# A change to a kernel

A Trainium2 kernel in raw Bass. Each change is traced through the code before it is run; then its result is given, and at the end why.

## The inputs

From the reference program:

~~~python
kernel_name = 'mk_vit_tower_d2_tok_img256_r4_c4d653'
~~~

The reference program's inputs, by name, type and shape:

~~~text
x: float32 [128, 1, 64, 64]
L0_tok_W: float32 [7, 64]
L0_tok_b: float32 [64]
L0_attn_Wk: float32 [64, 64]
L0_attn_bk: float32 [64]
L0_attn_Wq: float32 [64, 64]
L0_attn_bq: float32 [64]
L0_attn_Wv: float32 [64, 64]
L0_attn_bv: float32 [64]
L0_attn_Wr: float32 [64, 64]
L0_attn_br: float32 [64]
L0_ffn_gate_w: float32 [64, 16]
L0_ffn_gate_b: float32 [16]
L0_ffn_w1: float32 [16, 64, 128]
L0_ffn_w2: float32 [16, 64, 128]
L0_ffn_w3: float32 [16, 128, 64]
L1_attn_wqv_w: float32 [1536, 64]
L1_attn_wqv_b: float32 [1536]
L1_attn_wk: float32 [8, 64]
L1_attn_fanin_w: float32 [64, 64]
L1_attn_fanin_b: float32 [64]
L1_ffn_route_id: int32 [64]
L1_ffn_Wi: float32 [128, 64]
L1_ffn_bi: float32 [128]
L1_ffn_Wr: float32 [2, 16, 128, 128]
L1_ffn_br: float32 [2, 16, 128]
L1_ffn_Ws: float32 [2, 1, 128, 128]
L1_ffn_bs: float32 [2, 1, 128]
L1_ffn_Wo: float32 [64, 128]
L1_ffn_bo: float32 [64]
~~~

## The kernel

This version passes the check below. Parts that the changes do not touch are left out, as marked.

~~~python
from contextlib import ExitStack
import numpy as np
import concourse.bass as bass
from concourse import mybir
F32 = mybir.dt.float32
F16 = mybir.dt.float16
I32 = mybir.dt.int32
ALU = mybir.AluOpType
ACT = mybir.ActivationFunctionType
AX = mybir.AxisListType
P = 128
IMGS = 128
S = 64
D = 64
PAIRS = IMGS // 2
HEADS = 8
EXPERTS = 16
HID = 128
EPS = 1e-5
G4 = PAIRS // 4
# ... lines 21 to 25 left out
W_SCALE = 64.0
LO_SCALE = 2048.0
KA = 96
QK = HEADS * D
# ... lines 30 to 35 left out
def resize_rows(n, to=8):
    scale = n / to
# ... lines 38 to 77 left out
def build(nc, a, out, scratch):
    with ExitStack() as ctx:
# ... lines 80 to 84 left out
        xn = sb("xn", [P, PAIRS + 8, D])
        big = sb("big", [P, PAIRS * D])
        big2 = sb("big2", [P, 2 * EXPERTS * (HID + 1)])
        ident = sb("ident", [P, P])
        stat = sb("stat", [P, 6, PAIRS])
# ... lines 90 to 121 left out
        gst = sb("gst", [P, 7, 4])
        disp = sb("disp", [P, 2, 4, 8, EXPERTS])
        gT = sb("gT", [P, 2, 512])
        eye2 = sb("eye2", [P, D])
        yw = sb("yw", [P, 2, 512])
        hid = absd0[:, 0:2048].rearrange("p (a n) -> p a n", a=4)
        silu = absd0[:, 2048:3072].rearrange("p (a n) -> p a n", a=2)
        acc = absd0[:, 4096:5120].rearrange("p (a n) -> p a n", a=2)
        wqv = sb("wqv", [KA, 3 * QK])
        fan = sb("fan", [KA, D])
        wk_diag = sb("wk_diag", [KA, HEADS, D])
        pick = sb("pick", [P, 8, P], F16)
        neg_eye = sb("neg_eye", [P, P], F16)
# ... lines 135 to 137 left out
        xs1 = sb("xs1", [P, 2 * D])
        xT1 = sb("xT1", [KA, 2, P])
        xTq = sb("xTq", [KA, P])
        qk = sb("qk", [P, 2, 2, QK], F16)
# ... lines 142 to 150 left out
        attk = sb("attk", [P, HEADS, S])
        attq = sb("attq", [P, 4, P])
        vf = sb("vf", [P, 2, 2, 4, D])
# ... lines 154 to 157 left out
        wc = big2[:, 0:2 * EXPERTS * (HID + 1)].rearrange("p (l e n) -> p l e n", l=2, e=EXPERTS)
        ws = sb("ws", [HID, 2, HID + 1])
# ... lines 160 to 167 left out
        ps = [pp[:, i, :] for i in range(8)]
        x_in = [sem(f"x_in{k}") for k in range(4)]
        tok_in = sem("tok_in")
        attn_in = sem("attn_in")
# ... lines 172 to 180 left out
        ln_step = [sem(f"ln_step{k}") for k in range(4)]
        ln_sd = [sem(f"ln_sd{k}") for k in range(4)]
        xn_ready = [sem(f"xn_ready{k}") for k in range(4)]
        h_ready = [sem(f"h_ready{k}") for k in range(4)]
        x_all = big2[:, 0:PAIRS * D].rearrange("p (n j) -> p n j", j=64)
# ... lines 186 to 192 stand in the diff
            "out_ps", "out_sb")}
        moe_in = sem("moe_in")
        w12_in = sem("w12_in")
        w12_ready = sem("w12_ready")
        pads = sem("pads")
        C = {n: sem("c_" + n) for n in (
            "xs", "xT_ps", "xT_sb", "xh", "xl", "logit_ps", "logit_sb", "gate", "gap", "tanh", "disp",
            "gT_ps", "gT", "gb0", "gb1", "gb2", "gb3", "h1_ps", "h2_ps", "silu", "hid", "y_ps", "yw", "acc", "fin_ps", "sum", "eye2")}
        l1_in = sem("l1_in")
        X = {n: sem("d_" + n) for n in (
            "xs", "wk_in", "consts", "xT_ps", "xT_sb", "xTq", "q_ps", "k_ps", "qlo_ps", "klo_ps", "half", "tb0", "tb1",
            "diffD", "diffA", "red", "abs", "tree", "pooled", "e_ps", "esum", "et_ps", "etaken", "spread0", "spread1", "exp", "zr", "attk", "attq_ps", "attq",
            "o_ps", "tanh", "y", "yT_ps", "yT", "fan_ps", "hx", "sum", "vb_ps", "vb", "vf_ps", "vf")}
        mlp_in = sem("mlp_in")
        wc_ready = sem("wc_ready")
# ... lines 208 to 210 left out
        def layernorm_dve(dve, k):
            step = ln_step[k]
            total, mean, var, sd, r, t = (stat[:, n, :] for n in range(6))
            x = xn[:, 0:PAIRS, :]
            sq = big[:].rearrange("p (n d) -> p n d", d=D)
            dve.tensor_reduce(total, h[:], AX.X, ALU.add).then_inc(step, 1)
            dve.wait_ge(step, 1)
            dve.tensor_scalar(mean, total, 1.0 / D, None, ALU.mult).then_inc(step, 1)
            dve.wait_ge(step, 2)
            dve.tensor_tensor(x, h[:], mean.unsqueeze(2).to_broadcast([P, PAIRS, D]), ALU.subtract).then_inc(step, 1)
            dve.wait_ge(step, 3)
            dve.tensor_tensor(sq, x, x, ALU.mult).then_inc(step, 1)
            dve.wait_ge(step, 4)
            dve.tensor_reduce(total, sq, AX.X, ALU.add).then_inc(step, 1)
            dve.wait_ge(step, 5)
            dve.tensor_scalar(var, total, 1.0 / D, EPS, ALU.mult, ALU.add).then_inc(step, 1)
            dve.wait_ge(ln_sd[k], 1)
            dve.reciprocal(r, sd).then_inc(step, 1)
            dve.wait_ge(step, 7)
            dve.tensor_tensor(t, r, r, ALU.mult).then_inc(step, 1)
            dve.wait_ge(step, 8)
            dve.tensor_tensor(t, t, var, ALU.mult).then_inc(step, 1)
            dve.wait_ge(step, 9)
            dve.tensor_scalar(t, t, -0.5, 1.5, ALU.mult, ALU.add).then_inc(step, 1)
            dve.wait_ge(step, 10)
            dve.tensor_tensor(r, r, t, ALU.mult).then_inc(step, 1)
            dve.wait_ge(step, 11)
            dve.tensor_tensor(x, x, r.unsqueeze(2).to_broadcast([P, PAIRS, D]), ALU.mult).then_inc(xn_ready[k], 1)
# ... lines 239 to 244 stand in the diff
            at = slice(size * c, size * c + size)
            total, mean, var, sd, r, t = (stat[:, k, at] for k in range(6))
            x = xn[:, at, :]
            wide = [P, size, D]
            dve.wait_ge(X["sum"], size * c + size)
            dve.tensor_reduce(total, h[:, at, :], AX.X, ALU.add).then_inc(step, 1)
            dve.wait_ge(step, n + 1)
            dve.tensor_scalar(mean, total, 1.0 / D, None, ALU.mult).then_inc(step, 1)
            dve.wait_ge(step, n + 2)
            dve.tensor_tensor(x, h[:, at, :], mean.unsqueeze(2).to_broadcast(wide), ALU.subtract).then_inc(step, 1)
# ... lines 255 to 271 left out
            dve.tensor_tensor(r, r, t, ALU.mult).then_inc(step, 1)
            yield
            dve.wait_ge(step, n + 11)
            dve.tensor_tensor(x, x, r.unsqueeze(2).to_broadcast(wide), ALU.mult).then_inc(xn_ready[3], 1)
            yield
        def select_weights(eng, g, js, done):
            if g >= 3:
                eng.wait_ge(M["h2"], 4 * (g - 2))
            for j in js:
                r = eng.value_load(route[0:1, 4 * g + j:4 * g + j + 1], min_val=0, max_val=EXPERTS - 1)
                op = eng.tensor_copy(wsel[g % 3][:, :, j, :].unsqueeze(2), wc[:, :, bass.ds(r, 1), :])
            op.then_inc(M[done], 1)
# ... lines 284 to 290 stand in the diff
        w12_f = big2[:, 0:PAIRS * D].rearrange("p (w e n) -> p w e n", w=2, e=EXPERTS)
        @block.sync
        def _(sp):
            for k in range(4):
                sp.dma_start(x_all[:, 16 * k:16 * k + 16, :], a["x_rows"][:, 16 * k:16 * k + 16, :]).then_inc(x_in[k], 16)
            sp.dma_start(ident[:], a["c_ident"]).then_inc(attn_in, 16)
            sp.dma_start(same_head[:], a["c_head"]).then_inc(attn_in, 16)
            sp.wait_ge(zeroed, 1)
            for b in range(2):
                at = slice(64 * b, 64 * b + 64)
                sp.dma_start(wk_bd[at, at], a["wk0_t"]).then_inc(attn_in, 16)
                sp.dma_start(wqv_bd[at, 0, at], a["wq0_t"]).then_inc(attn_in, 16)
                sp.dma_start(wqv_bd[at, 1, at], a["wv0_t"]).then_inc(attn_in, 16)
                sp.dma_start(wr_bd[at, at], a["wr0_t"]).then_inc(attn_in, 16)
                sp.dma_start(bk2[at, :], a["L0_attn_bk"].unsqueeze(1)).then_inc(attn_in, 16)
# ... lines 306 to 311 stand in the diff
                sp.dma_start(rows[u], tok_rows[:, u, :]).then_inc(tok_out, 16)
            sp.wait_ge(tok_out, 16 * 8)
            sp.dma_start(h[:], scratch.rearrange("(n m) d -> m n d", m=P)).then_inc(h_in, 16)
            sp.wait_ge(rowed_ps, 4)
# ... lines 316 to 330 stand in the diff
            sp.dma_start(wi[0:D, :], a["wi_t"]).then_inc(mlp_in, 16)
            sp.dma_start(wi[D:D + 1, :], a["L1_ffn_bi"].unsqueeze(0)).then_inc(mlp_in, 16)
            sp.wait_ge(w12_ready, 2)
            sp.dma_start(wc, a["wrb_t"]).then_inc(mlp_in, 16)
# ... lines 335 to 340 stand in the diff
                    if not (first and k < 4):
                        sp.wait_ge(C["yw"], 8 * g + k - 3)
                    sp.dma_start(gB[0:64, k % 4, :],
# ... lines 344 to 355 stand in the diff
                for kind in range(2):
                    for part in range(2):
                        if b == 0:
                            sp.wait_ge(X["half"], 4 * p + 2 * kind + part + 1)
                        for half in range(2):
                            src = qk[64 * b + 32 * half:64 * b + 32 * half + 32, kind, part, :]
                            to = slice(64 * kind + 32 * part, 64 * kind + 32 * part + 32)
                            dst = blocks[to, b, :, half, :] if kind == 0 else blocks[to, b, half, :, :]
                            sp.dma_start(dst, src.unsqueeze(1).to_broadcast([32, 2, QK])).then_inc(X[f"tb{b}"], 16)
            def spread(p, odd, b, j, first):
                if j == 0:
                    sp.wait_ge(X["red"], ND * (2 * p + b) + 8)
                else:
                    sp.wait_ge(X["red"], ND * (2 * p + b + 1))
                    sp.wait_ge(X["pooled"], 2 * p + b + 1)
                    sp.wait_ge(X["etaken"], p + 1)
                if not first:
# ... lines 373 to 380 stand in the diff
                    for j in range(2):
                        for b in range(2):
# ... lines 383 to 392 stand in the diff
                    pair(2 * i + odd, odd, 4, bass.ds(2 * i + odd + 2, 1))
            for j in range(2):
                for b in range(2):
                    spread(PAIRS - 1, 1, b, j, False)
            sp.wait_ge(X["tb0"], FILL * (PAIRS + 1))
            sp.wait_ge(X["xs"], 16 * (PAIRS + 2))
            for g in range(G4):
# ... lines 400 to 402 left out
            sp.wait_ge(M["out"], 16 * G4)
        @block.tensor
        def _(pe):
# ... lines 406 to 512 left out
            def moe_weights(g, b):
                pe.wait_ge(C["disp"], 3 * g + 3)
                for j in range(4):
                    mm = pe.transpose(ps[7][:, P * j:P * j + P], disp[:, b, j, :, :].rearrange("p c e -> p (c e)"), ident[:])
                mm.then_inc(C["gT_ps"], 1)
            def moe_down(n, k, first):
                pe.wait_ge(C["hid"], 2 * n + 2)
                if not first:
                    pe.wait_ge(C["yw"], n - 1)
# ... lines 522 to 525 left out
            def moe_sum(g, b, turned):
                pe.wait_ge(C["acc"], 7 * (g + 1))
                pe.wait_ge(C["xT_sb"], turned)
                pe.wait_ge(C["xh"], turned)
                pe.wait_ge(C["xl"], turned)
# ... lines 531 to 537 stand in the diff
                    n = 8 * g + k
                    for e in range(2):
                        if not (first and k == 0):
                            pe.wait_ge(C["silu"], 2 * n + e - 1)
                        pe.matmul(ps[e], w12_hi[:, 0, 2 * k + e, :], x2[:, b, :], start=True, stop=False)
                        pe.matmul(ps[e], w12_lo[:, 0, 2 * k + e, :], x2[:, b, :], start=False, stop=True).then_inc(C["h1_ps"], 1)
                        if not (first and k == 0):
                            pe.wait_ge(C["hid"], 2 * n + e - 1)
                        pe.matmul(ps[2 + e], w12_hi[:, 1, 2 * k + e, :], x2[:, b, :], start=True, stop=False)
# ... lines 547 to 552 stand in the diff
                        moe_turn(g + 1)
                    if k == 2:
                        pe.wait_ge(C["gT"], g + 1)
                        moe_gate(g + 1)
                        if not first:
                            moe_sum(g - 1, 1 - b, g + 2)
                    if k == 7:
                        moe_weights(g + 1, 1 - b)
            moe_turn(0)
            moe_gate(0)
# ... lines 563 to 596 stand in the diff
                    pe.wait_ge(X["attq"], p - 1)
                pe.matmul(ps[6], xT1[:, odd, :], wqv[:, 2 * QK:3 * QK], start=True, stop=True).then_inc(X["vb_ps"], 1)
            def values_f(p, odd):
                pe.wait_ge(X["vb"], p + 1)
                for image in range(2):
                    for half in range(2):
                        w = wqv[:, QK:2 * QK].rearrange("k (n o d) -> k n o d", o=2, d=D)[:, :, half, :]
# ... lines 604 to 606 left out
            def turn_attn(p):
                pe.wait_ge(X["attk"], p + 1)
# ... lines 609 to 685 left out
            def pair(q, odd, at):
# ... lines 687 to 717 left out
                if at >= 1:
# ... lines 719 to 729 stand in the diff
                for odd in range(2):
                    pair(2 * i + odd, odd, 4)
            last = PAIRS - 1
# ... lines 733 to 736 left out
            pe.wait_ge(X["sum"], last - 1)
            sum_e(last, False, False)
            turn_e(last)
            pe.wait_ge(X["etaken"], PAIRS)
# ... lines 741 to 806 left out
        def _(act):
# ... lines 808 to 838 left out
            for g in range(G8):
# ... lines 840 to 842 left out
                for b in range(2):
                    half = slice(64 * b, 64 * b + 64)
# ... lines 845 to 860 left out
            def moe_x(g, b):
                act.wait_ge(C["xT_ps"], g + 1)
                act.wait_ge(C["logit_ps"], g)
                nc.scalar.copy(xT4[0:D, :], ps[6][0:D, :]).then_inc(C["xT_sb"], 1)
                nc.scalar.copy(x2[0:D, b, :], ps[6][0:D, :]).then_inc(C["xh"], 1)
            def moe_weights(g, b, at):
                act.wait_ge(C["gT_ps"], g + 1)
                if at >= 1:
                    act.wait_ge(C["yw"], 8 * (g - 1))
                nc.scalar.copy(gT[:, b, :], ps[7]).then_inc(C["gT"], 1)
            def spread_gates(g, b, k, first):
                if not (first and k < 4):
# ... lines 873 to 908 stand in the diff
                for image in range(2):
                    at = slice(64 * image, 64 * image + 64)
                    nc.scalar.copy(xTq[0:D, at].rearrange("d (i x t) -> d x i t", i=2, x=4),
                                   ps[7][0:D, at].rearrange("d (x i t) -> d x i t", x=4, i=2)).then_inc(X["xTq"], 1)
            def high_q(p, first):
                act.wait_ge(X["q_ps"], p + 1)
                if not first:
                    act.wait_ge(X["tb0"], FILL * p)
                    act.wait_ge(X["tb1"], FILL * p)
                nc.scalar.activation(qk[:, 0, 0, :], ps[6], ACT.Copy, scale=1.0 / LO_SCALE).then_inc(X["half"], 1)
            def high_k(p):
                act.wait_ge(X["k_ps"], p + 1)
                nc.scalar.activation(qk[:, 1, 0, :], ps[6], ACT.Copy, scale=1.0 / LO_SCALE).then_inc(X["half"], 1)
# ... lines 922 to 927 stand in the diff
                    act.wait_ge(X["o_ps"], p - 1)
                nc.scalar.copy(vb[:, odd].rearrange("p h d -> p (h d)"), ps[6]).then_inc(X["vb"], 1)
            def values_f(p, odd):
                act.wait_ge(X["vf_ps"], p + 1)
                nc.scalar.copy(vf[:, odd].rearrange("p i n d -> p (i n d)"), ps[6]).then_inc(X["vf"], 1)
# ... lines 933 to 977 left out
            def pair(q, odd, at):
# ... lines 979 to 1015 left out
                    exponentials(q - 1, 2, at == 1)
# ... lines 1017 to 1028 stand in the diff
                for odd in range(2):
                    pair(2 * i + odd, odd, 4)
            last = PAIRS - 1
# ... lines 1032 to 1036 left out
            def root(c):
                act.wait_ge(ln_step[3], 11 * c + 6)
# ... lines 1039 to 1076 left out
        def _(dve):
# ... lines 1078 to 1086 left out
            for t in (xT4[D:D + 1, :], xT1[D:D + 1], xTq[D:D + 1, :], yT[D:D + 1, :], xT5[D:D + 1]):
                dve.memset(t, 1.0).then_inc(pads, 1)
            for half in range(2):
                at = slice(64 * half, 64 * half + 64)
                for b in range(2):
                    dve.memset(pair_ones[at, b, 2 * b + half:2 * b + half + 1], 1.0)
# ... lines 1093 to 1096 left out
            for u in range(8):
                dve.wait_ge(tok_ps, u + 1)
# ... lines 1099 to 1104 stand in the diff
            dve.wait_ge(w12_ready, 1)
            dve.scalar_tensor_tensor(out=w12_lo[:].rearrange("p w e n -> p (w e n)"), in0=big2[:, 0:PAIRS * D], scalar=W_SCALE,
                                     in1=w12_hi[:].rearrange("p w e n -> p (w e n)"), op0=ALU.mult,
                                     op1=ALU.subtract).then_inc(w12_ready, 1)
            dve.wait_ge(attn_in, ATTN_IN)
            dve.tensor_tensor(eye2[:], ident[:, 0:D], ident[:, D:P], ALU.add).then_inc(C["eye2"], 1)
# ... lines 1111 to 1174 left out
            def gating(g, b):
                m1, m2, r1, r2 = (gst[:, n, :] for n in range(4))
                gap, th = gst[:, 4, :], gst[:, 5, :]
# ... lines 1178 to 1184 left out
                def wide(v):
# ... lines 1186 to 1199 left out
                dve.tensor_tensor(gap, m2, m1, ALU.subtract).then_inc(C["gap"], 1)
# ... lines 1201 to 1218 left out
            def weigh(g, b, k, at):
                dve.wait_ge(C["y_ps"], 8 * g + k + 1)
                dve.wait_ge(C[f"gb{k % 4}"], 32 * (2 * g + k // 4 + 1))
                if k == 0:
                    if at >= 2:
                        dve.wait_ge(C["fin_ps"], g - 1)
                    out = acc[:, b, :]
                else:
                    if not (at == 0 and k < 3):
                        dve.wait_ge(C["acc"], 7 * g + k - 2 if k > 2 else 7 * g)
                    out = yw[:, k % 2, :]
                dve.tensor_tensor(out, ps[4 + k % 2], gB[:, k % 4, :], ALU.mult).then_inc(C["yw"], 1)
            def add_up(g, at):
# ... lines 1232 to 1238 stand in the diff
                    for e in range(2):
                        dve.wait_ge(C["h2_ps"], 2 * n + e + 1)
                        dve.wait_ge(C["silu"], 2 * n + e + 1)
                        if not (at == 0 and k < 2):
                            dve.wait_ge(C["y_ps"], n - 1)
                        dve.scalar_tensor_tensor(out=hid[:, 2 * (k % 2) + e, :], in0=ps[2 + e], scalar=1.0 / W_SCALE,
                                                 in1=silu[:, e, :], op0=ALU.mult, op1=ALU.mult).then_inc(C["hid"], 1)
                        if gates is not None and k >= 3:
# ... lines 1247 to 1282 stand in the diff
                dve.reciprocal(zst[:, 1, :], zst[:, 0, :]).then_inc(X["zr"], 1)
            def gated(p):
                dve.wait_ge(X["tanh"], p + 1)
                dve.wait_ge(X["o_ps"], p + 1)
                dve.scalar_tensor_tensor(out=osb[:, 1, 0, :], in0=osb[:, 0, 0, :], scalar=1.0, in1=ps[7][:, P:P + D],
                                         op0=ALU.add, op1=ALU.mult).then_inc(X["y"], 1)
            def finish(p, slot):
                dve.wait_ge(X["fan_ps"], p + 1)
                dve.tensor_tensor(h[:, slot, :], ps[7][:, 192:256].unsqueeze(1), h[:, slot, :], ALU.add).then_inc(X["sum"], 1)
# ... lines 1292 to 1297 left out
            def pair(q, odd, slot, at):
                for b in range(2):
                    if at >= 2:
                        dve.wait_ge(X[f"spread{b}"], SPREAD * (q - 1))
                    for d in range(ND):
                        reduce(2 * q + b, odd, b, d)
                        if b == 0 and d == 3:
                            if at >= 3:
                                finish(q - 3, slot)
                            if at >= 2:
# ... lines 1308 to 1315 stand in the diff
                    pair(2 * i + odd, odd, bass.ds(2 * i + odd - 3, 1), 4)
            last = PAIRS - 1
            reciprocals(last - 1)
            finish(last - 2, slice(last - 2, last - 1))
            dve.wait_ge(X["pooled"], 2 * last + 1)
            dve.wait_ge(X["abs"], 2 * NA * (2 * last + 1) + 2 * NP)
            dve.tensor_reduce(score[:, 1, 1, 16 * ND:16 * ND + 16 * NP], absd[1], AX.X, ALU.add).then_inc(X["pooled"], 1)
            def add_output(g):
                dve.wait_ge(M["o_ps"], g + 1)
# ... lines 1325 to 1331 stand in the diff
            next(norm)
            select_weights(dve, 0, (3,), "seld")
            reciprocals(last)
            next(norm)
            finish(last - 1, slice(last - 1, last))
            next(norm)
            select_weights(dve, 1, (3,), "seld")
            gated(last)
            for i in range(G4 + 4):
# ... lines 1341 to 1344 left out
                if i < 4 * (PARTS - 1):
                    if i % 4 == 0:
                        norm = layernorm_part(dve, i // 4 + 1)
# ... lines 1348 to 1351 left out
        def _(pool):
            def linear_q(g, step, stat, op, done):
                pool.wait_ge(B[step], g + 1)
                qq = qv[g % 2][:, :, 0, :].rearrange("p u (n k) -> p u n k", k=8)
                nc.gpsimd.tensor_tensor(qq, qq, qst[:, g % 2, stat].unsqueeze(3).to_broadcast([P, 4, 16, 8]), op).then_inc(B[done], 1)
            for g in range(G8):
                linear_q(g, "qmax", 0, ALU.subtract, "qcen")
                linear_q(g, "qrec", 2, ALU.mult, "qnorm")
            def load_x(g, at, first):
# ... lines 1361 to 1392 stand in the diff
                for m, w in enumerate((32, 16, 8, 4, 2)):
                    if m:
                        pool.wait_ge(X["tree"], 5 * s + m)
                    nc.gpsimd.tensor_tensor(x[:, :, 0:w], x[:, :, 0:w], x[:, :, w:2 * w], ALU.add).then_inc(X["tree"], 1)
# ... lines 1397 to 1399 left out
                nc.gpsimd.tensor_tensor(score[:, odd, b, 16 * ND:16 * ND + 16 * NP].unsqueeze(2), x[:, :, 0:1], x[:, :, 1:2],
                                        ALU.add).then_inc(X["pooled"], 1)
# ... lines 1402 to 1415 left out
            with pool.Fori(2, PAIRS // 2) as i:
                for odd in range(2):
                    pair(2 * i + odd, odd, 4)
            last = PAIRS - 1
            normalise(last - 1, False)
            def output_bias(c):
# ... lines 1422 to 1428 stand in the diff
            for g in range(1, G4):
                select_weights(pool, g, (0, 1, 2), "selp")
# ... lines 1431 to 1454 left out
~~~

## The check

Each version is built for the chip and then run in the instruction-level simulator with its race detector on. The run must end, and the outputs must be finite and agree with the reference within bounds. A version can fail by a data race, a semaphore race, a deadlock, NaN or inf, wrong values, a read of memory that it has not written, or a refusal by the build. The simulator fills memory that was never written with NaN and refuses most reads of bytes that still belong to an earlier tile. The race detector takes semaphore waits and drains, with what follows from them, as order. Queue order serves between TensorE's matmuls and transposes, except in the row-tile case below; on another engine it does not order a compute instruction's write after an earlier compute instruction's read, whatever the distance. It also counts as data races, when nothing orders them, two engines on one PSUM bank and 32-partition quadrant, reads included; two matmuls from different row tiles of one tiling mode into one bank and quadrant; and two Pool instructions in which different Q7 cores both read or both write the same 16 partitions, the cores being counted from each operand's start partition. A wait on an engine's compute instruction covers its earlier compute instructions. Most reads of SBUF or PSUM bytes last written under another tensor's name are refused, padding included.

## Change 1, to the kernel above

~~~diff
--- before.py
+++ after.py
@@ -186,7 +186,7 @@
         tok_rows = big[:].rearrange("p (u n) -> p u n", u=8)
         absd = [t[:, 0:NP * 1024].rearrange("p (n w) -> p n w", w=D) for t in (absd0, absd1)]
         abse = [t[:, NP * 1024:NA * 1024].rearrange("p (m n) -> p m n", m=4) for t in (absd0, absd1)]
-        wk_b = big[0:D, 0:QK].rearrange("p (h d) -> p h d", d=D)
+        wk_b = attk[0:D]
         B = {n: sem("b_" + n) for n in (
             "k_ps", "k_sb", "kmax", "kcen", "kexp", "ksum", "krec", "qv_ps", "qv_sb", "qmax", "qcen",
             "qexp", "qsum", "qrec", "qnorm", "kT_ps", "kT_sb", "qT_ps", "qT_sb", "ctx_ps", "ctx_sb", "att_ps", "att_sb",
@@ -239,6 +239,64 @@
         def layernorm_act(act, k):
             act.wait_ge(ln_step[k], 6)
             nc.scalar.activation(stat[:, 3, :], stat[:, 2, :], ACT.Sqrt).then_inc(ln_sd[k], 1)
+        MID_AT = (slice(0, 48), slice(48, PAIRS))
+        MID, MID_VAR = 3 * 4 + 9, (3 * 4 + 2, 4 + 2)
+        def layernorm_mid(dve, c):
+            step, n, at = ln_step[2], MID * c, MID_AT[c]
+            squares2 = big[:].rearrange("p (n d) -> p n d", d=D)
+            chunks = [slice(k, k + 16) for k in range(at.start, at.stop, 16)]
+            m = len(chunks)
+            total, mean, var, sd, r, t = (stat[:, k, at] for k in range(6))
+            wide = [P, 16, D]
+            dve.wait_ge(C["sum"], at.stop // 4)
+            for x in chunks:
+                dve.tensor_reduce(stat[:, 0, x], h[:, x, :], AX.X, ALU.add).then_inc(step, 1)
+                if x.stop < at.stop:
+                    yield
+            n += m
+            dve.wait_ge(step, n)
+            dve.tensor_scalar(mean, total, 1.0 / D, None, ALU.mult).then_inc(step, 1)
+            n += 1
+            yield
+            dve.wait_ge(step, n)
+            for x in chunks:
+                dve.tensor_tensor(xn[:, x, :], h[:, x, :], stat[:, 1, x].unsqueeze(2).to_broadcast(wide), ALU.subtract).then_inc(step, 1)
+                yield
+            for k, x in enumerate(chunks):
+                dve.wait_ge(step, n + k + 1)
+                dve.tensor_tensor(squares2[:, x, :], xn[:, x, :], xn[:, x, :], ALU.mult).then_inc(step, 1)
+                yield
+            n += m
+            for k, x in enumerate(chunks):
+                dve.wait_ge(step, n + k + 1)
+                dve.tensor_reduce(stat[:, 0, x], squares2[:, x, :], AX.X, ALU.add).then_inc(step, 1)
+                if x.stop < at.stop:
+                    yield
+            n += 2 * m
+            dve.wait_ge(step, n)
+            dve.tensor_scalar(var, total, 1.0 / D, EPS, ALU.mult, ALU.add).then_inc(step, 1)
+            n += 1
+            assert n == MID * c + MID_VAR[c]
+            yield
+            dve.wait_ge(ln_sd[2], c + 1)
+            dve.reciprocal(r, sd).then_inc(step, 1)
+            dve.wait_ge(step, n + 1)
+            dve.tensor_tensor(t, r, r, ALU.mult).then_inc(step, 1)
+            dve.wait_ge(step, n + 2)
+            dve.tensor_tensor(t, t, var, ALU.mult).then_inc(step, 1)
+            dve.wait_ge(step, n + 3)
+            dve.tensor_scalar(t, t, -0.5, 1.5, ALU.mult, ALU.add).then_inc(step, 1)
+            dve.wait_ge(step, n + 4)
+            dve.tensor_tensor(r, r, t, ALU.mult).then_inc(step, 1)
+            dve.wait_ge(step, n + 5)
+            yield
+            for x in chunks:
+                op = dve.tensor_tensor(xn[:, x, :], xn[:, x, :], stat[:, 4, x].unsqueeze(2).to_broadcast(wide), ALU.mult)
+                if x.stop < at.stop:
+                    op.then_inc(step, 1)
+                else:
+                    op.then_inc(xn_ready[2], 1)
+                yield
         def layernorm_part(dve, c):
             step, n = ln_step[3], 11 * c
             size = PAIRS // PARTS
@@ -284,7 +342,8 @@
         ATTN_IN = 16 * 18
         MOE_IN = 16 * 5
         FILL, SPREAD = 16 * 8, 16 * 2
-        L1_IN = 16 * 6
+        L1_IN = 16 * 4
+        WC = 10
         GATE = 14
         MLP_IN = 16 * 6
         PADS = 19
@@ -306,6 +365,10 @@
                 sp.dma_start(br2[at, :], a["L0_attn_br"].unsqueeze(1)).then_inc(attn_in, 16)
                 sp.dma_start(bqv[:, 0, b, :], a["L0_attn_bq"].partition_broadcast(P)).then_inc(attn_in, 16)
                 sp.dma_start(bqv[:, 1, b, :], a["L0_attn_bv"].partition_broadcast(P)).then_inc(attn_in, 16)
+            sp.wait_ge(pads, PADS)
+            sp.dma_start(wk_b, a["L1_attn_wk"].partition_broadcast(D)).then_inc(X["wk_in"], 16)
+            sp.dma_start(wqv[0:D, :], a["wqv_t"]).then_inc(X["wk_in"], 16)
+            sp.dma_start(wqv[D:D + 1, :], a["L1_attn_wqv_b"].unsqueeze(0)).then_inc(X["wk_in"], 16)
             rows = scratch.rearrange("(u m c) d -> u m (c d)", u=8, m=P)
             for u in range(8):
                 sp.wait_ge(tok_sb, u + 1)
@@ -316,15 +379,12 @@
             for n, w in enumerate(("L0_ffn_w1", "L0_ffn_w2")):
                 for b in range(2):
                     sp.dma_start(w12_f[64 * b:64 * b + 64, n, :, :], a[w].rearrange("e d n -> d e n")).then_inc(w12_in, 16)
-            sp.wait_ge(pads, PADS)
             sp.dma_start(w3[:], a["L0_ffn_w3"].rearrange("e n o -> n e o")).then_inc(moe_in, 16)
             sp.dma_start(gate[0:D, :], a["L0_ffn_gate_w"]).then_inc(moe_in, 16)
             sp.dma_start(gate[D:D + 1, :], a["L0_ffn_gate_b"].unsqueeze(0)).then_inc(moe_in, 16)
             sp.dma_start(rank[:], a["c_rank"]).then_inc(moe_in, 16)
             sp.dma_start(row_of[:], a["c_row"]).then_inc(l1_in, 16)
             sp.dma_start(pick[:].rearrange("p a b -> p (a b)"), a["c_pick"]).then_inc(moe_in, 16)
-            sp.dma_start(wqv[0:D, :], a["wqv_t"]).then_inc(l1_in, 16)
-            sp.dma_start(wqv[D:D + 1, :], a["L1_attn_wqv_b"].unsqueeze(0)).then_inc(l1_in, 16)
             sp.dma_start(fan[0:D, :], a["fanin_t"]).then_inc(l1_in, 16)
             sp.dma_start(fan[D:D + 1, :], a["L1_attn_fanin_b"].unsqueeze(0)).then_inc(l1_in, 16)
             sp.dma_start(route[:], a["L1_ffn_route_id"].unsqueeze(0)).then_inc(l1_in, 16)
@@ -335,6 +395,8 @@
             sp.dma_start(ws[:], a["wsb_t"]).then_inc(mlp_in, 16)
             sp.dma_start(wo[:], a["wo_t"]).then_inc(mlp_in, 16)
             sp.dma_start(bo[:], a["L1_ffn_bo"].partition_broadcast(P)).then_inc(mlp_in, 16)
+            def load_pair(at):
+                sp.dma_start(xs1[:, 0:D].unsqueeze(1), xn[:, at, :]).then_inc(X["xs"], 16)
             def spread_gates(g, b, first):
                 sp.wait_ge(C["gT"], g + 1)
                 for k in range(8):
@@ -344,12 +406,13 @@
                                  gT[2 * k:P:EXPERTS, b, :].unsqueeze(1).to_broadcast([8, 8, 512])).then_inc(C[f"gb{k % 4}"], 16)
             for b in range(2):
                 spread_gates(b, b, b == 0)
-            with sp.Fori(1, G4 // 2) as i:
+            with sp.Fori(1, G4 // 2 - 1) as i:
                 for b in range(2):
                     spread_gates(2 * i + b, b, False)
-            sp.wait_ge(C["sum"], G4)
+            spread_gates(G4 - 2, 0, False)
             sp.wait_ge(xn_ready[2], 1)
-            sp.dma_start(wk_b, a["L1_attn_wk"].partition_broadcast(D)).then_inc(X["wk_in"], 16)
+            load_pair(slice(0, 1))
+            spread_gates(G4 - 1, 1, False)
             def fill_blocks(p, b, first):
                 if not first:
                     sp.wait_ge(X["diffA"], 2 * NA * (2 * (p - 1) + b + 1))
@@ -373,8 +436,6 @@
                     sp.wait_ge(X["exp"], p)
                 sp.dma_start(attn[64 * b + 32 * j:64 * b + 32 * j + 32, 0:S, :].rearrange("p s h -> p (s h)"),
                              score[:, odd, b, P * j:P * j + P]).then_inc(X[f"spread{b}"], 16)
-            def load_pair(at):
-                sp.dma_start(xs1[:, 0:D].unsqueeze(1), xn[:, at, :]).then_inc(X["xs"], 16)
             def pair(q, odd, at, following):
                 fill_blocks(q, 1, at == 0)
                 if at >= 1:
@@ -383,10 +444,12 @@
                             spread(q - 1, 1 - odd, b, j, at == 1)
                 fill_blocks(q + 1, 0, False)
                 load_pair(following)
-            load_pair(slice(0, 1))
+            sp.wait_ge(C["yw"], 8 * G4)
             fill_blocks(0, 0, True)
             load_pair(slice(1, 2))
             for q in range(4):
+                if q == 1:
+                    sp.wait_ge(xn_ready[2], 2)
                 pair(q, q % 2, q, slice(q + 2, q + 3))
             with sp.Fori(2, PAIRS // 2) as i:
                 for odd in range(2):
@@ -531,7 +594,27 @@
                 for j in range(4):
                     mm = pe.matmul(ps[6][:, D * j:D * j + D], acc[:, b, P * j:P * j + P], eye2[:], start=True, stop=True)
                 mm.then_inc(C["fin_ps"], 1)
-            def moe_group(g, b, first, second=False):
+            def turn(p, at):
+                if at >= 3:
+                    pe.wait_ge(X["sum"], p - 3)
+                if at == 2:
+                    pe.wait_ge(X["etaken"], p - 2)
+                pe.wait_ge(X["xs"], 16 * (p + 1))
+                pe.transpose(ps[7][:, 0:P], xs1[:], ident[:]).then_inc(X["xT_ps"], 1)
+            def queries(p, at):
+                pe.wait_ge(X["xTq"], 2 * p + 2)
+                if at >= 1:
+                    pe.wait_ge(X["vf"], p - 1)
+                elif p:
+                    pe.wait_ge(C["sum"], G4)
+                pe.matmul(ps[6], xTq[:], wqv[:, 0:QK], start=True, stop=True).then_inc(X["q_ps"], 1)
+            def keys(p, odd):
+                pe.wait_ge(X["half"], 4 * p + 2)
+                pe.matmul(ps[6], xT1[:, odd, :], wk_diag[:].rearrange("p h d -> p (h d)"), start=True, stop=True).then_inc(X["k_ps"], 1)
+            def low(p, odd, kind):
+                pe.wait_ge(X["half"], 4 * p + 2 * kind + 1)
+                pe.matmul(ps[6], neg_eye[:], qk[:, kind, 0, :], start=False, stop=True, skip_group_check=True).then_inc(X["klo_ps" if kind else "qlo_ps"], 1)
+            def moe_group(g, b, first, second=False, last=False):
                 pe.wait_ge(C["xh"], g + 1)
                 pe.wait_ge(C["xl"], g + 1)
                 for k in range(8):
@@ -547,6 +630,23 @@
                         pe.matmul(ps[2 + e], w12_lo[:, 1, 2 * k + e, :], x2[:, b, :], start=False, stop=True).then_inc(C["h2_ps"], 1)
                     if not (first and k == 0):
                         moe_down(n - 1, (k - 1) % 8, first and k < 3)
+                    if last:
+                        if k == 1:
+                            pe.wait_ge(C["gT"], G4)
+                            turn(0, 0)
+                        if k == 2:
+                            moe_sum(g - 1, 1 - b, g + 1)
+                        if k == 4:
+                            pe.wait_ge(X["consts"], 3)
+                            pe.wait_ge(C["sum"], G4 - 1)
+                            queries(0, 0)
+                        if k == 5:
+                            low(0, 0, 0)
+                        if k == 6:
+                            keys(0, 0)
+                        if k == 7:
+                            low(0, 0, 1)
+                        continue
                     if k == 0:
                         if not (first or second):
                             pe.wait_ge(C["sum"], g - 1)
@@ -563,34 +663,14 @@
             moe_weights(0, 0)
             moe_group(0, 0, True)
             moe_group(1, 1, False, True)
-            with pe.Fori(1, G4 // 2) as i:
+            with pe.Fori(1, G4 // 2 - 1) as i:
                 for b in range(2):
                     moe_group(2 * i + b, b, False)
+            moe_group(G4 - 2, 0, False)
+            moe_group(G4 - 1, 1, False, last=True)
             moe_down(8 * G4 - 1, 7, False)
-            moe_sum(G4 - 1, 1, G4 + 1)
-            pe.wait_ge(l1_in, L1_IN)
-            pe.wait_ge(C["sum"], G4)
-            pe.wait_ge(C["gT"], G4 + 1)
-            pe.wait_ge(xn_ready[2], 1)
-            pe.wait_ge(X["consts"], 3)
-            def turn(p, at):
-                if at >= 3:
-                    pe.wait_ge(X["sum"], p - 3)
-                if at == 2:
-                    pe.wait_ge(X["etaken"], p - 2)
-                pe.wait_ge(X["xs"], 16 * (p + 1))
-                pe.transpose(ps[7][:, 0:P], xs1[:], ident[:]).then_inc(X["xT_ps"], 1)
-            def queries(p, at):
-                pe.wait_ge(X["xTq"], 2 * p + 2)
-                if at >= 1:
-                    pe.wait_ge(X["vf"], p - 1)
-                pe.matmul(ps[6], xTq[:], wqv[:, 0:QK], start=True, stop=True).then_inc(X["q_ps"], 1)
-            def keys(p, odd):
-                pe.wait_ge(X["half"], 4 * p + 2)
-                pe.matmul(ps[6], xT1[:, odd, :], wk_diag[:].rearrange("p h d -> p (h d)"), start=True, stop=True).then_inc(X["k_ps"], 1)
-            def low(p, odd, kind):
-                pe.wait_ge(X["half"], 4 * p + 2 * kind + 1)
-                pe.matmul(ps[6], neg_eye[:], qk[:, kind, 0, :], start=False, stop=True, skip_group_check=True).then_inc(X["klo_ps" if kind else "qlo_ps"], 1)
+            pe.wait_ge(X["half"], 4)
+            moe_sum(G4 - 1, 1, G4)
             def values_b(p, odd, at):
                 pe.wait_ge(X["half"], 4 * (p + 2))
                 if at >= 3:
@@ -719,11 +799,6 @@
                     values_b(q - 1, 1 - odd, at)
                 for b in range(2):
                     image(q, b, at, extra)
-            turn(0, 0)
-            queries(0, 0)
-            low(0, 0, 0)
-            keys(0, 0)
-            low(0, 0, 1)
             for q in range(4):
                 pair(q, q % 2, q)
             with pe.Fori(2, PAIRS // 2) as i:
@@ -873,36 +948,6 @@
                     act.wait_ge(C["yw"], 8 * g + k - 3)
                 act.dma_start(gB[64:P, k % 4, :],
                               gT[2 * k + 1:P:EXPERTS, b, :].unsqueeze(1).to_broadcast([8, 8, 512])).then_inc(C[f"gb{k % 4}"], 16)
-            def moe_group(g, b, first):
-                act.wait_ge(C["gT"], g + 1)
-                for k in range(2):
-                    spread_gates(g, b, k, first)
-                for k in range(8):
-                    n = 8 * g + k
-                    for e in range(2):
-                        act.wait_ge(C["h1_ps"], 2 * n + e + 1)
-                        if not (first and k == 0):
-                            act.wait_ge(C["hid"], 2 * n + e - 1)
-                        nc.scalar.activation(silu[:, e, :], ps[e], ACT.Silu, scale=1.0 / W_SCALE).then_inc(C["silu"], 1)
-                    if k < 6:
-                        spread_gates(g, b, k + 2, first)
-                    if k == 0:
-                        moe_x(g + 1, 1 - b)
-                    if k == 5:
-                        act.wait_ge(C["gap"], g + 2)
-                        nc.scalar.activation(gst[:, 5, :], gst[:, 4, :], ACT.Tanh, scale=0.5).then_inc(C["tanh"], 1)
-                    if k == 7:
-                        moe_weights(g + 1, 1 - b, 0 if first else 1)
-            moe_x(0, 0)
-            act.wait_ge(C["gap"], 1)
-            nc.scalar.activation(gst[:, 5, :], gst[:, 4, :], ACT.Tanh, scale=0.5).then_inc(C["tanh"], 1)
-            moe_weights(0, 0, 0)
-            for b in range(2):
-                moe_group(b, b, b == 0)
-            with act.Fori(1, G4 // 2) as i:
-                for b in range(2):
-                    moe_group(2 * i + b, b, False)
-            layernorm_act(act, 2)
             def prepare_x(p, odd):
                 act.wait_ge(X["xT_ps"], p + 1)
                 nc.scalar.copy(xT1[0:D, odd, :], ps[7][0:D, 0:P]).then_inc(X["xT_sb"], 1)
@@ -922,6 +967,55 @@
             def low(p, kind):
                 act.wait_ge(X["klo_ps" if kind else "qlo_ps"], p + 1)
                 nc.scalar.copy(qk[:, kind, 1, :], ps[6]).then_inc(X["half"], 1)
+            def middle_root(c):
+                act.wait_ge(ln_step[2], (MID_VAR[0], MID + MID_VAR[1])[c])
+                at = MID_AT[c]
+                nc.scalar.activation(stat[:, 3, at], stat[:, 2, at], ACT.Sqrt).then_inc(ln_sd[2], 1)
+            def moe_group(g, b, first, root=False, last=False):
+                act.wait_ge(C["gT"], g + 1)
+                for k in range(2):
+                    spread_gates(g, b, k, first)
+                for k in range(8):
+                    n = 8 * g + k
+                    for e in range(2):
+                        act.wait_ge(C["h1_ps"], 2 * n + e + 1)
+                        if not (first and k == 0):
+                            act.wait_ge(C["hid"], 2 * n + e - 1)
+                        nc.scalar.activation(silu[:, e, :], ps[e], ACT.Silu, scale=1.0 / W_SCALE).then_inc(C["silu"], 1)
+                    if k < 6:
+                        spread_gates(g, b, k + 2, first)
+                    if root and k == 2:
+                        middle_root(0)
+                    if last:
+                        if k == 1:
+                            prepare_x(0, 0)
+                        if k == 4:
+                            high_q(0, True)
+                        if k == 5:
+                            low(0, 0)
+                        if k == 6:
+                            high_k(0)
+                        if k == 7:
+                            low(0, 1)
+                        continue
+                    if k == 0:
+                        moe_x(g + 1, 1 - b)
+                    if k == 5:
+                        act.wait_ge(C["gap"], g + 2)
+                        nc.scalar.activation(gst[:, 5, :], gst[:, 4, :], ACT.Tanh, scale=0.5).then_inc(C["tanh"], 1)
+                    if k == 7:
+                        moe_weights(g + 1, 1 - b, 0 if first else 1)
+            moe_x(0, 0)
+            act.wait_ge(C["gap"], 1)
+            nc.scalar.activation(gst[:, 5, :], gst[:, 4, :], ACT.Tanh, scale=0.5).then_inc(C["tanh"], 1)
+            moe_weights(0, 0, 0)
+            for b in range(2):
+                moe_group(b, b, b == 0)
+            with act.Fori(1, G4 // 2 - 1) as i:
+                for b in range(2):
+                    moe_group(2 * i + b, b, False)
+            moe_group(G4 - 2, 0, False, root=True)
+            moe_group(G4 - 1, 1, False, last=True)
             def values_b(p, odd, first):
                 act.wait_ge(X["vb_ps"], p + 1)
                 if not first:
@@ -1017,12 +1111,8 @@
                 absolute(s, 1, 5, q, first)
                 if at >= 1:
                     exponentials(q - 1, 3, at == 1)
-            act.wait_ge(pads, PADS)
-            prepare_x(0, 0)
-            high_q(0, True)
-            low(0, 0)
-            high_k(0)
-            low(0, 1)
+            middle_root(1)
+            act.wait_ge(C["fin_ps"], G4)
             for q in range(4):
                 pair(q, q % 2, q)
             with act.Fori(2, PAIRS // 2) as i:
@@ -1099,6 +1189,14 @@
                 dve.tensor_tensor(tok_rows[:, u, :].rearrange("p (c d) -> p c d", d=D),
                                   ps[4 + u % 2].rearrange("p (c d) -> p c d", d=D),
                                   tok_b[:].unsqueeze(1).to_broadcast([P, 8, D]), ALU.add).then_inc(tok_sb, 1)
+            dve.wait_ge(attn_in, ATTN_IN)
+            dve.wait_ge(X["wk_in"], 16 * 3)
+            dve.memset(wk_diag[D:KA], 0.0)
+            dve.tensor_scalar(neg_eye[:], ident[:], -LO_SCALE, None, ALU.mult).then_inc(X["consts"], 1)
+            dve.tensor_scalar(wqv[:, 0:QK], wqv[:, 0:QK], LO_SCALE, None, ALU.mult).then_inc(X["consts"], 1)
+            dve.scalar_tensor_tensor(out=wk_diag[0:D], in0=wk_b, scalar=LO_SCALE,
+                                     in1=ident[0:D, 0:D].unsqueeze(1).to_broadcast([D, HEADS, D]),
+                                     op0=ALU.mult, op1=ALU.mult).then_inc(X["consts"], 1)
             dve.wait_ge(h_in, 16)
             dve.wait_ge(tok_out, 16 * 8)
             layernorm_dve(dve, 0)
@@ -1232,7 +1330,7 @@
                 dve.wait_ge(C["fin_ps"], g + 1)
                 hg = h[:, at, :]
                 dve.tensor_tensor(hg, ps[6][:, 0:4 * D].rearrange("p (n d) -> p n d", d=D), hg, ALU.add).then_inc(C["sum"], 1)
-            def moe_group(g, b, last, at):
+            def moe_group(g, b, last, at, norm=None, pieces=(), final=False):
                 gates = None
                 for k in range(8):
                     n = 8 * g + k
@@ -1247,36 +1345,33 @@
                             next(gates, None)
                     if not (at == 0 and k == 0):
                         weigh(g if k else g - 1, b if k else 1 - b, (k - 1) % 8, at if k else at - 1)
-                    if k == 0:
+                    if k == 0 and not final:
                         low_x(g + 1, 1 - b)
-                    if k == 2:
+                    if k == 2 and not final:
                         gates = gating(g + 1, 1 - b)
                         next(gates)
                     if k == 3 and at >= 1:
                         add_up(g - 1, last)
-                    if k == 7:
+                    if k == 7 and not final:
                         for _ in gates:
                             pass
+                    if k in pieces:
+                        next(norm)
             low_x(0, 0)
             for _ in gating(0, 0):
                 pass
             for b in range(2):
                 moe_group(b, b, slice(4 * b - 4, 4 * b), b)
-            with dve.Fori(1, G4 // 2) as i:
+            with dve.Fori(1, G4 // 2 - 2) as i:
                 for b in range(2):
                     moe_group(2 * i + b, b, bass.ds(8 * i + 4 * b - 4, 4), 2)
+            norm = layernorm_mid(dve, 0)
+            for g, pieces in ((G4 - 4, (4, 5, 6, 7)), (G4 - 3, (0, 1, 2, 4, 5, 7)), (G4 - 2, (0, 1, 3, 4, 5, 6)), (G4 - 1, ())):
+                moe_group(g, g % 2, slice(4 * g - 4, 4 * g), 2, norm, pieces, g == G4 - 1)
             weigh(G4 - 1, 1, 7, 2)
             add_up(G4 - 1, slice(4 * G4 - 4, 4 * G4))
-            dve.wait_ge(C["sum"], G4)
-            layernorm_dve(dve, 2)
-            dve.memset(wk_diag[D:KA], 0.0)
-            dve.tensor_scalar(neg_eye[:], ident[:], -LO_SCALE, None, ALU.mult).then_inc(X["consts"], 1)
-            dve.wait_ge(l1_in, L1_IN)
-            dve.tensor_scalar(wqv[:, 0:QK], wqv[:, 0:QK], LO_SCALE, None, ALU.mult).then_inc(X["consts"], 1)
-            dve.wait_ge(X["wk_in"], 16)
-            dve.scalar_tensor_tensor(out=wk_diag[0:D], in0=wk_b, scalar=LO_SCALE,
-                                     in1=ident[0:D, 0:D].unsqueeze(1).to_broadcast([D, HEADS, D]),
-                                     op0=ALU.mult, op1=ALU.mult).then_inc(X["consts"], 1)
+            for _ in layernorm_mid(dve, 1):
+                pass
             def reciprocals(p):
                 dve.wait_ge(X["exp"], p + 1)
                 dve.wait_ge(X["attk"], p)
@@ -1308,8 +1403,9 @@
                                 reciprocals(q - 2)
                         if b == 1 and d == 7 and at >= 2:
                             gated(q - 2)
-            dve.wait_ge(X["hx"], 1)
             for q in range(4):
+                if q == 3:
+                    dve.wait_ge(X["hx"], 4)
                 pair(q, q % 2, slice(q - 3, q - 2), q)
             with dve.Fori(2, PAIRS // 2) as i:
                 for odd in range(2):
@@ -1325,7 +1421,7 @@
                 dve.wait_ge(M["hb"], g // PARTS + 1)
                 hg = h[:, 4 * g:4 * g + 4, :]
                 dve.tensor_tensor(hg, ps[4][:, 0:4 * D].rearrange("p (n d) -> p n d", d=D), hg, ALU.add).then_inc(M["fin"], 1)
-            dve.wait_ge(wc_ready, 4)
+            dve.wait_ge(wc_ready, WC)
             norm = layernorm_part(dve, 0)
             next(norm)
             gated(last - 1)
@@ -1361,32 +1457,46 @@
                 if not first:
                     pool.wait_ge(C["xT_ps"], g)
                 nc.gpsimd.tensor_copy(xs4[:].rearrange("p (n d) -> p n d", d=D), xn[:, at, :]).then_inc(C["xs"], 1)
-            def moe_group(g, b, following):
+            def add_shared(n):
+                if n == 0:
+                    pool.wait_ge(mlp_in, MLP_IN)
+                    for l in range(2):
+                        nc.gpsimd.tensor_tensor(ws[:, l, 0:HID], ws[:, l, 0:HID], ident[:], ALU.add).then_inc(wc_ready, 1)
+                    pool.wait_ge(wc_ready, 2)
+                l, e = n // 4, slice(4 * (n % 4), 4 * (n % 4) + 4)
+                nc.gpsimd.tensor_tensor(wc[:, l, e], wc[:, l, e], ws[:, l, :].unsqueeze(1).to_broadcast([P, 4, HID + 1]),
+                                        ALU.add).then_inc(wc_ready, 1)
+            def add_x(c):
+                x = slice(16 * c, 16 * c + 16)
+                nc.gpsimd.tensor_tensor(h[:, x, :], h[:, x, :], xn[:, x, :], ALU.add).then_inc(X["hx"], 1)
+            def moe_group(g, b, following, first=False, last=False):
                 for k in range(1, 8):
                     pool.wait_ge(C["yw"], 8 * g + k + 1)
                     if k > 1:
                         pool.wait_ge(C["acc"], 7 * g + k - 1)
                     nc.gpsimd.tensor_tensor(acc[:, b, :], acc[:, b, :], yw[:, k % 2, :], ALU.add).then_inc(C["acc"], 1)
-                    if k == 2:
+                    if k == 2 and following is not None:
                         load_x(g + 2, following, False)
+                    if first and k >= 4:
+                        add_shared(4 * b + k - 4)
+                    if last:
+                        if k == 2:
+                            pool.wait_ge(xn_ready[2], 1)
+                        if k in (2, 4, 6):
+                            add_x(k // 2 - 1)
             pool.wait_ge(xn_ready[1], 1)
             load_x(0, slice(0, 4), True)
             load_x(1, slice(4, 8), False)
             for b in range(2):
-                moe_group(b, b, slice(4 * b + 8, 4 * b + 12))
-            with pool.Fori(1, G4 // 2) as i:
+                moe_group(b, b, slice(4 * b + 8, 4 * b + 12), True)
+            with pool.Fori(1, G4 // 2 - 1) as i:
                 for b in range(2):
                     moe_group(2 * i + b, b, bass.ds(8 * i + 4 * b + 8, 4))
-            pool.wait_ge(mlp_in, MLP_IN)
+            moe_group(G4 - 2, 0, None)
+            moe_group(G4 - 1, 1, None, last=True)
             pool.wait_ge(l1_in, L1_IN)
-            for l in range(2):
-                nc.gpsimd.tensor_tensor(ws[:, l, 0:HID], ws[:, l, 0:HID], ident[:], ALU.add).then_inc(wc_ready, 1)
-            pool.wait_ge(wc_ready, 2)
-            for l in range(2):
-                nc.gpsimd.tensor_tensor(wc[:, l], wc[:, l], ws[:, l, :].unsqueeze(1).to_broadcast([P, EXPERTS, HID + 1]),
-                                        ALU.add).then_inc(wc_ready, 1)
-            pool.wait_ge(xn_ready[2], 1)
-            nc.gpsimd.tensor_tensor(h[:], h[:], xn[:, 0:PAIRS, :], ALU.add).then_inc(X["hx"], 1)
+            pool.wait_ge(xn_ready[2], 2)
+            add_x(3)
             def batch(s, p, odd, b, at):
                 x = absd[b]
                 pool.wait_ge(X["abs"], 2 * NA * s + 2 * NP)
@@ -1422,7 +1532,7 @@
                 pool.wait_ge(ln_step[3], 11 * c + 3)
                 hc = h[:, PAIRS // PARTS * c:PAIRS // PARTS * (c + 1), :]
                 nc.gpsimd.tensor_tensor(hc, hc, bo[:].unsqueeze(1).to_broadcast([P, PAIRS // PARTS, D]), ALU.add).then_inc(M["hb"], 1)
-            pool.wait_ge(wc_ready, 4)
+            pool.wait_ge(wc_ready, WC)
             select_weights(pool, 0, (0, 1, 2), "selp")
             output_bias(0)
             normalise(last, False)
~~~

### Trace

1. Hunks, in order.
- `wk_b` moves from `big[0:D, 0:QK]` to `attk[0:D]`.
- `layernorm_mid` is new: `ln_step[2]`, `stat`, `xn`, `big`, split at slot 48.
- `L1_IN` becomes 64 and `WC` = 10.
- SP loads `wk_b` and `wqv` early on `wk_in`, with the `pads` wait moved up.
- SP loads pair 0 between the gate spreads of groups 14 and 15, then waits `yw` 128 and, at q == 1, `xn_ready[2]` 2.
- PE runs turn, queries, low and keys of pair 0 inside group 15, on `ps[7]` and `ps[6]`. Its waits on `l1_in`, `gT` 17 and `xn_ready[2]` go.
- ACT mirrors this, with `middle_root`.
- DVE makes the constants early, interleaves the norm and waits `hx` 4 at q == 3.
- Pool spreads `add_shared` over groups 0 and 1, and `add_x` over group 15.

2. Semaphore totals. `l1_in` keeps `row_of`, two `fan` loads and `route`: 4*16 = 64. `wk_in` gets three DMAs, and DVE waits for 48. `moe_in` keeps five. `wc_ready` gets 2 from `ws` and 8 from `wc` (n = 0..7), which is 10.

3. `layernorm_mid`, part 0, m = 3. Totals end at step 3, mean 4, subtract 7, squares 10, reduces 13, var 14, which equals MID_VAR[0]. The reciprocal gives 15 and the following ops 16, 17, 18, 19. Two of the final multiplies give 21 = MID, and the third raises `xn_ready[2]`. Part 1, m = 1: 22, 23, 24, 25, 26, 27, and 21 + 6 = 27. Every in-body wait names a count reached by the operation it needs: squares wait 5, 6, 7 and reduces wait 8, 9, 10.

4. Yields of part 0: 2, 1, 3, 3, 2, 1, 1, 3 = 16. Pieces: 4 + 6 + 6 = 16. Var falls at yield 12, group 14 k = 1. ACT's root stands at its k = 2, and DVE waits `ln_sd[2]` at k = 3. No cycle. The first `next`, group 12 k = 4, waits `sum` 12, which `add_up(11)` supplied at k = 3, so slots 0..47 of `h` are final.

5. Does the early write of `xn[0:48]` hit a Pool `load_x` read? Slots 0..47 feed groups 0..11, whose last load sits in Pool's group 9. `sum` 12 rests on `fin_ps`, which rests on `acc` 84, a later Pool increment. The Trainium skill's PSUM page says that an increment attached to an engine instruction fires on its completion. Ordered. Slots 48..63 are rewritten only after `sum` 16.

6. Loop bounds. Pool's Fori covers groups 2..13, loading up to x of group 15. PE and ACT loops cover 2..13, then 14 and 15 are explicit. DVE's covers 2..11, then 12..15. Group 14 still makes turn, gate and weights 15, so `gT`, `xT_sb`, `xh` and `xl` end at 16. The last `moe_sum(14, 0, 16)` is satisfiable.

7. Deadlock around `load_pair(0)`? SP has issued all spreads of group 14 before it waits `xn_ready[2]`, which DVE raises at group 14 k = 6. PE's `turn(0, 0)` at group 15 k = 1 needs that DMA and `gT` 16, which ACT supplies in group 14. `queries` at k = 4 waits `sum` 15, from DVE k = 3, which needs `y_ps` and h matmuls issued by PE before that point. It closes.

8. PSUM in group 15. `ps[7]`: the transpose waits `gT` 16, after ACT's last copy. `ps[6]`: `moe_sum(14)` at k = 2, DVE reads it (sum 15), queries with start=True at k = 4, `low` with start=False at k = 5. The PSUM page of the Trainium skill says a `first_mm` matmul clears bits only in its own bank, and the work between goes to banks 0..5, so the accumulation holds. `keys` waits `half` 2, `low` waits `half` 3, and `moe_sum(15)` waits `half` 4.

9. `queries(1, 0)` would overwrite `ps[6]` while DVE adds group 15: the new `elif p` waits `sum` 16, assuming the left-out `pair` passes at = 0. Banks 0..5 at pair 0: `moe_sum(15)` waits `acc` 112, hence `yw` 128, hence all DVE reads; `hid` covers ACT's `silu` reads.

10. `absd0` holds `acc`, which PE reads in `moe_sum(15)`. ACT waits `fin_ps` 16 before its pairs, and DVE's `add_up(15)` does too.

11. Constants early. SP waits `pads` before loading; DVE waits `attn_in` and `wk_in` before `h_in`, and SP issues those DMAs before the row stores DVE later needs. The printed `pads` memsets precede the token loop. `attk` is its own tensor and [64, 8, 64] matches. Memset at partition 64 is aligned. PE sees them through `consts` 3. `xT1` and `xTq` pad rows reach PE and ACT through SP's `pads` wait and `xs`.

12. `h` against `add_x`: Pool touches slots 0..47 after `xn_ready[2]` 1, while DVE's `add_up(14)` and `add_up(15)` write 56..63. The first `finish` is in pair 3, behind `hx` 4. SP and Pool both only read `xn`.

13. PE's lost `l1_in` wait. Who orders `fan`? Pool waits `l1_in` before any `batch`; `pooled` gates the second-half `spread`, which feeds the exponentials, the output matmul and finally the fan matmul. Ordered. `row_of` is also on `l1_in`, and its use is in left-out lines. Whether PE uses it for an e-sum of pair 0 with no Pool increment behind it, the printed lines do not show.

14. `big` as squares scratch during groups 12 to 15: no printed alias is live there (`tok_rows` is finished, `wk_b` has moved, `w12_f` and `wc` lie in `big2`). `blocks` may be filled before `layernorm_mid(1)`; its storage is left out. `wc` additions in groups 0 and 1 wait `mlp_in`, itself behind `w12_ready` 2.

15. Weighing: counts and cross-engine cycles close. The riskiest new access is the reuse of `ps[6]` for pair 0 beside the MoE sums, closed by `pe.wait_ge(C["sum"], G4 - 1)`, `pe.wait_ge(X["half"], 4)` and the `elif p` wait. The remaining doubt is a data race through `row_of` or a hidden alias of `big`. The forecast is a pass.

Verdict before the run: it passes the check (chance of passing: 66 in 100).

### Result

The version passed the check. It also gave the right result on a Trainium2 chip.

## Why change 1 passed

A near version failed with a data race:

~~~text
RaceCondition: Single-core race (core 0)
READ(stat) without proper synchronization with prior op WRITE(stat) which is DVE instruction #936, but this READ is only synchronized with DVE instructions through #935.
Prior Instruction I-7647 : DVE TensorReduce wait:S[c_sum]>=16 out=[dt.float32@stat_set+48:[[384, 128], [1, 16]]] in=[dt.float32@h_set+3072:[[4096, 128], [64, 16], [1, 64]]] op=AluOpType.add axis=AxisListType.X  update:S[ln_step2]++1
[cut]
~~~

From that version to this one:

~~~diff
--- before.py
+++ after.py
@@ -241,5 +241,5 @@
             nc.scalar.activation(stat[:, 3, :], stat[:, 2, :], ACT.Sqrt).then_inc(ln_sd[k], 1)
         MID_AT = (slice(0, 48), slice(48, PAIRS))
-        MID, MID_VAR = 3 * 4 + 8, (3 * 4 + 2, 4 + 2)
+        MID, MID_VAR = 3 * 4 + 9, (3 * 4 + 2, 4 + 2)
         def layernorm_mid(dve, c):
             step, n, at = ln_step[2], MID * c, MID_AT[c]
~~~

The fragile place is the base of the second part of `layernorm_mid`, `step, n, at = ln_step[2], MID * c, MID_AT[c]`. Part 0 raises `ln_step[2]` by 3 totals, 1 mean, 3 subtracts, 3 squares, 3 reduces, 1 var, 5 root steps and 2 of the 3 final multiplies: 21. The third multiply raises `xn_ready[2]` instead. With `MID` = 21 the slot 48..63 total makes 22, and the mean waits for 22.

The near version had `3 * 4 + 8` = 20. Its mean waited for 21, which part 0 had already supplied. The message names the `TensorReduce` into `stat+48`, 16 wide, DVE #936, covered only through #935. The reader is likely the following `tensor_scalar` into `mean`; #935 is likely `add_up`, covered by the `c_sum` wait. ACT's `middle_root(1)` would likewise wait for 26, one short of var. The assert cannot see this, because `MID * c` stands on both sides.

The deciding rule, from the message and the Trainium skill's VectorE page, is that queue order on DVE does not make a read after a write safe; with no explicit drain between them, a semaphore must cover the writer. The count itself comes from the code. Pair 0's early use of `ps[6]` is held by the `sum` 15, `half` 4 and `sum` 16 waits.

The trace in hindsight. Step 3 decided it: its recount to 21, then 22 to 27, is exact, though step 15 ranks `ps[6]` as the riskiest access instead. Step 6 is false in "The last `moe_sum(14, 0, 16)`": the last call is `moe_sum(G4 - 1, 1, G4)`, that is (15, 1, 16); both waits can be met. The 16 yields against 16 pieces, the loop bounds and the `l1_in`, `wk_in` and `wc_ready` totals recount correctly. Step 9 rested on the left-out body of PE's `pair`, step 11 partly on left-out `pads` lines, step 13 on left-out uses of `fan` and `row_of`, and step 14 on the unseen storage of `blocks`. The pass settles those doubts for the simulator's race detector; the chip run shows a right result.

To carry over. When a layer norm is split into parts that share one step semaphore, recount every increment of the first part, leaving out the one sent to another semaphore, and check that the second part's first wait exceeds that total; an assert with the same base on both sides does not test it.
